# A change to a kernel

A Trainium2 kernel in raw Bass. Each change is traced through the code before it is run; then its result is given, and at the end why.

## The inputs

From the reference program:

~~~python
kernel_name = 'mk_recurrent_d1_jaxref_r4_818ee7'
_drawn_inputs = setup_inputs
def setup_inputs(seed: int=0):
    np.random.seed(seed)
    _w = jnp.asarray
    def _L0_attn_setup():
        import jax, jax.numpy as jnp
        import numpy as np
        THETA_BASE = 10000.0
        def _rope_tables(head_dim, seq_len):
            inv_freq = 1.0 / THETA_BASE ** (jnp.arange(0, head_dim, 2, dtype=jnp.float32) / head_dim)
            pos = jnp.arange(seq_len, dtype=jnp.float32)
            angles = pos[:, None] * inv_freq[None, :]
            angles = jnp.concatenate([angles, angles], axis=1)
            return (jnp.cos(angles), jnp.sin(angles))
        def _apply_rope(x, cos, sin):
            hd = x.shape[-1]
            x1, x2 = (x[..., :hd // 2], x[..., hd // 2:])
            rotated = jnp.concatenate([-x2, x1], axis=-1)
            return x * cos + rotated * sin
        key = jax.random.key(seed)
        ks = jax.random.split(key, 5)
        b, s, d = (2, 512, 256)
        x = jax.random.normal(ks[0], (b, s, d), dtype=jnp.float32)
        scale = 1.0 / np.sqrt(d)
        W_q = jax.random.normal(ks[1], (d, d), dtype=jnp.float32) * scale
        W_k = jax.random.normal(ks[2], (d, d), dtype=jnp.float32) * scale
        W_v = jax.random.normal(ks[3], (d, d), dtype=jnp.float32) * scale
        W_o = jax.random.normal(ks[4], (d, d), dtype=jnp.float32) * scale
        return {'x': x, 'W_q': W_q, 'W_k': W_k, 'W_v': W_v, 'W_o': W_o}
    _L0_attn_in = _L0_attn_setup()
    def _L0_ffn_setup():
        import jax, jax.numpy as jnp
        import numpy as np
        DIM = 256
        MLP_MULT = 4
        NUM_EXPERTS = 8
        EXPERT_HIDDEN = MLP_MULT * DIM // NUM_EXPERTS
        key = jax.random.key(seed)
        k_x, k_r, k_fc, k_pj = jax.random.split(key, 4)
        x = jax.random.normal(k_x, (4, 1024, DIM), dtype=jnp.float32)
        w_router = jax.random.normal(k_r, (NUM_EXPERTS, DIM), dtype=jnp.float32) * (1.0 / np.sqrt(DIM))
        w_fc = jax.random.normal(k_fc, (NUM_EXPERTS, EXPERT_HIDDEN, DIM), dtype=jnp.float32) * (1.0 / np.sqrt(DIM))
        w_proj = jax.random.normal(k_pj, (NUM_EXPERTS, DIM, EXPERT_HIDDEN), dtype=jnp.float32) * (1.0 / np.sqrt(EXPERT_HIDDEN))
        return {'x': x, 'w_router': w_router, 'w_fc': w_fc, 'w_proj': w_proj}
    _L0_ffn_in = _L0_ffn_setup()
    _d = {'L0_attn_x': _L0_attn_in['x'], 'L0_attn_W_q': _L0_attn_in['W_q'], 'L0_attn_W_k': _L0_attn_in['W_k'], 'L0_attn_W_v': _L0_attn_in['W_v'], 'L0_attn_W_o': _L0_attn_in['W_o'], 'L0_ffn_w_router': _L0_ffn_in['w_router'], 'L0_ffn_w_fc': _L0_ffn_in['w_fc'], 'L0_ffn_w_proj': _L0_ffn_in['w_proj']}
    _x0 = _d['L0_attn_x']
    _d['L0_attn_x'] = jax.random.normal(jax.random.fold_in(jax.random.key(seed), 1), (16, 1024, 256), dtype=_x0.dtype)
    del _x0
    return _d
def setup_inputs(seed=0):
    import zlib
    import numpy as np
    out = dict(_drawn_inputs(seed))
    spreads = {}
    factors = {}
    for name, (base, spread) in spreads.items():
        noise = np.random.default_rng([zlib.crc32(name.encode()), seed]).standard_normal(out[name].shape)
        drawn = base * np.exp(spread * noise) if base else spread * noise
        out[name] = jnp.asarray(drawn.astype(out[name].dtype))
    for name, factor in factors.items():
        out[name] = (out[name] * factor).astype(out[name].dtype)
    return out
~~~

## The kernel

This version passes the check below. Parts that the changes do not touch are left out, as marked.

~~~python
from contextlib import ExitStack
import numpy as np
import concourse.bass as bass
from concourse import mybir
F32 = mybir.dt.float32
BF16 = mybir.dt.bfloat16
F32R = mybir.dt.float32r
U32 = mybir.dt.uint32
ALU = mybir.AluOpType
ACT = mybir.ActivationFunctionType
P = 128
B, S, D = 16, 1024, 256
H, HD = 16, 16
E, HID = 8, 128
EPS = 1e-5
GH = 4
NG = H // GH
GW = GH * HD
TOK = 512
SUB = TOK // P
NT = B * S // TOK
TPB = S // TOK
DC = D // P
PARTS = 3
SLOT_Q = (0, 0, 0, 1, 1, 2)
SLOT_K = (0, 1, 2, 0, 1, 0)
KS = len(SLOT_Q) * HD
VW = 2 * HD
VP = HD + 1
V_ROW = GH * VP
LOWEST = -3.0e38
NB = S // P
NS = NT * SUB
V_COLS = NB * V_ROW + VW - VP
KM = KS + PARTS
LOADS = 2 * len(SLOT_Q) + 1
LOAD = 16 * LOADS
BLK = 256
NBLK = B * S // BLK + E
def routing_tables(nc, ctx):
    slot = ctx.enter_context(nc.sbuf_tensor("slot", [P, NS], U32))
    block_expert = ctx.enter_context(nc.sbuf_tensor("block_expert", [P, NBLK], U32))
    return slot, block_expert
XS = 8
def expert_operands(nc, ctx):
    xs_sb = ctx.enter_context(nc.sbuf_tensor("xs_sb", [P, XS, BLK // P, D], F32))
    w_all = ctx.enter_context(nc.sbuf_tensor("w_all", [P, E, DC * HID + D], F32))
    xs_loaded = [ctx.enter_context(nc.semaphore(f"xs_loaded{r}")) for r in range(XS)]
    weights_loaded = ctx.enter_context(nc.semaphore("weights_loaded"))
    return xs_sb, w_all, xs_loaded, weights_loaded
def block_rows(dram, n):
    return dram[n * BLK:(n + 1) * BLK].rearrange("(p s) d -> p (s d)", s=BLK // P)
def constants(nc, ctx):
    ident_f = ctx.enter_context(nc.sbuf_tensor("ident_f", [P, P], F32))
# ... lines 55 to 65 stand in the diff
    dump = ctx.enter_context(nc.sbuf_tensor("dump", [P, 2, S], BF16))
    rows_done = ctx.enter_context(nc.semaphore("rows_done"))
    return row_max, dump, rows_done
def choice(nc, ctx):
    def sb(name, shape, dt=F32):
        return ctx.enter_context(nc.sbuf_tensor(name, shape, dt))
    return (sb("logits", [P, NS, E]), sb("ids_sb", [P, E]), sb("earlier", [P, P], BF16), sb("ones_b", [P, P], BF16),
            sb("lower_e", [P, E, E]), sb("block_start", [P, B * S // BLK]), sb("block_id", [P, NBLK]))
def load_operand(sp, i, parts_dram, v_dram, b, r, q, k, v, loaded):
    if i < 2 * len(SLOT_Q):
        a, slot = divmod(i, len(SLOT_Q))
        dst, part = (q, k)[a], (SLOT_Q, SLOT_K)[a][slot]
        src = parts_dram[:, a, part].rearrange("(b c) (d g h) t -> b g d c (h t)", c=TPB, g=NG, h=GH)[b, r]
        sp.dma_start(dst[slot:KS:len(SLOT_Q)], src).then_inc(loaded, 16)
    else:
        src = v_dram[:, r].rearrange("(b c) p n -> b p c n", c=TPB)[b]
        sp.dma_start(v[:, 0:NB * V_ROW].rearrange("p (c n) -> p c n", c=TPB), src).then_inc(loaded, 16)
def project_phase(nc, ctx, x, w_all, rope, expert_ids, parts_dram, v_dram, xn_dram, first_in, first_max, chosen_from,
                  consts):
    def sb(name, shape, dt=F32):
        return ctx.enter_context(nc.sbuf_tensor(name, shape, dt))
    def bank(name):
        return ctx.enter_context(nc.psum_tensor(name, [P, 512], F32))
    def sem(name):
        return ctx.enter_context(nc.semaphore(name))
    row_max, dump, rows_done = first_max
    logits, ids_sb, earlier, ones_b, lower_e, block_start, block_id = chosen_from
    ident, ident_b, mask = consts
    NQKV = w_all.shape[1]
    XR = 3
    w_all_raw = sb("w_all_raw", [P, DC, NQKV])
    w_all_hl = [sb(f"w_all_{n}", [P, DC, NQKV], F32R) for n in ("hi", "lo")]
    rope_sb = sb("rope_sb", [P, 2, S])
    x_sb = sb("x_sb", [P, XR, SUB, D])
# ... lines 100 to 111 left out
    v_sb = sb("v_sb", [P, 2, NG, SUB, V_ROW])
    parts = sb("parts", [P, 2, 2, PARTS, 2 * TOK], BF16)
    pairs = [ctx.enter_context(nc.psum_tensor(f"ps_{n}", [P, 1024], F32)) for n in ("f", "vr")]
    ps_f, ps_vr = [[pair[:, 512 * i:512 * (i + 1)] for i in range(2)] for pair in pairs]
    ps_qk = [bank(f"ps_qk{i}") for i in range(4)]
    x_loaded = [sem(f"x_loaded{u}") for u in range(XR)]
# ... lines 118 to 122 left out
    consts_ready = sem("consts_ready")
    stats_done = sem("stats_done")
    var_ready = sem("var_ready")
    rstd_ready = sem("rstd_ready")
    shift_ready = sem("shift_ready")
# ... lines 128 to 130 left out
    xT_lo_ready = sem("xT_lo_ready")
    vr_ready = sem("vr_ready")
    logits_ready = sem("logits_ready")
    v_ready = sem("v_ready")
    qk_ready = sem("qk_ready")
    qk_used = sem("qk_used")
    product = sem("product")
    part1_done = sem("part1_done")
    rest_ready = sem("rest_ready")
    part2_done = sem("part2_done")
    part3_done = sem("part3_done")
    parts_stored = [sem(f"parts_stored{u}") for u in range(2)]
# ... lines 143 to 154 stand in the diff
    block = ctx.enter_context(nc.Block())
    @block.sync
    def _(sp):
        def load_x(t):
            sp.dma_start(x_sb[:, t % XR], x[t].rearrange("(s p) d -> p s d", p=P)).then_inc(x_loaded[t % XR], 16)
        def store_xn(t):
            sp.dma_start(xn_dram[t], xn[:, t % 2].rearrange("p s d -> p (s d)")).then_inc(xn_stored[t % 2], 16)
        def store_parts(t):
            u = t % 2
            for a in range(2):
                sp.wait_ge(part3_done, 2 * t + a + 1)
                sp.dma_start(parts_dram[t, a].rearrange("r (k p) t -> p r k t", p=P),
                             parts[:, u, a].rearrange("p r (k t) -> p r k t", k=2)).then_inc(parts_stored[u], 16)
        load_x(0)
        sp.dma_start(w_all_raw[:], w_all.rearrange("(c p) n -> p c n", p=P)).then_inc(w_loaded, 16)
        load_x(1)
        sp.dma_start(rope_sb[:], rope).then_inc(tables_loaded, 16)
        sp.dma_start(ids_sb[:], expert_ids).then_inc(tables_loaded, 16)
        load_x(2)
        sp.wait_ge(xn_ready, SUB)
        store_xn(0)
        load_x(3)
        for t in range(NT):
            u = t % 2
            if t + 1 < NT:
                sp.wait_ge(xn_ready, SUB * (t + 2))
                store_xn(t + 1)
                if t + 4 < NT:
                    load_x(t + 4)
            if t > 0:
                store_parts(t - 1)
            if t == FIRST_GROUP_AT:
                for j in range(TPB):
# ... lines 188 to 194 stand in the diff
        store_parts(NT - 1)
        for u in range(2):
# ... lines 197 to 203 stand in the diff
            u = t % 2
            pool.wait_ge(stats_done, 2 * SUB * (t + 1))
            if t >= 2:
                pool.wait_ge(xn_ready, SUB * (t - 1))
            if t >= 1:
                pool.wait_ge(shift_ready, t)
            nc.gpsimd.tensor_scalar(var_eps[:], mv[:, u, :, 1], EPS, None, ALU.add).then_inc(var_ready, 1)
            nc.gpsimd.tensor_scalar(minus_mean[:], mv[:, u, :, 0], -1.0, None, ALU.mult).then_inc(var_ready, 1)
            pool.wait_ge(var_ready, 2 * t + 2)
            nc.gpsimd.tensor_tensor(rstd[:, u], var_eps[:], minus_half[:], ALU.pow).then_inc(rstd_ready, 1)
            pool.wait_ge(rstd_ready, t + 1)
            nc.gpsimd.tensor_tensor(shift[:, u], minus_mean[:], rstd[:, u], ALU.mult).then_inc(shift_ready, 1)
        nc.gpsimd.memset(ident[:], 0.0).then_inc(consts_zeroed, 1)
        nc.gpsimd.memset(minus_half[:], -0.5).then_inc(consts_zeroed, 1)
        pool.wait_ge(consts_zeroed, 2)
        nc.gpsimd.affine_select(out=ident[:], in_=ident[:], compare_op=ALU.not_equal, fill=1.0, base=0,
                                pattern=[[-1, P]], channel_multiplier=1).then_inc(consts_ready, 1)
        scale(0)
# ... lines 222 to 228 stand in the diff
        nc.gpsimd.memset(lower_e[:], 1.0).then_inc(consts_zeroed, 1)
        pool.wait_ge(consts_zeroed, 6)
        nc.gpsimd.affine_select(out=mask[:, S - P:S], in_=mask[:, S - P:S], compare_op=ALU.is_ge, fill=LOWEST,
                                base=0, pattern=[[-1, P]], channel_multiplier=1).then_inc(consts_ready, 1)
        nc.gpsimd.affine_select(out=ident_b[:], in_=ident_b[:], compare_op=ALU.not_equal, fill=1.0, base=0,
                                pattern=[[-1, P]], channel_multiplier=1).then_inc(consts_ready, 1)
        nc.gpsimd.affine_select(out=earlier[:], in_=earlier[:], compare_op=ALU.is_ge, fill=0.0, base=-1,
                                pattern=[[1, P]], channel_multiplier=-1).then_inc(consts_ready, 1)
        nc.gpsimd.affine_select(out=lower_e[:], in_=lower_e[:], compare_op=ALU.is_ge, fill=0.0, base=-1,
                                pattern=[[1, E], [-1, E]], channel_multiplier=0).then_inc(consts_ready, 1)
        nc.gpsimd.iota(block_start[:], pattern=[[BLK, B * S // BLK]], base=0, channel_multiplier=0,
                       allow_small_or_imprecise_dtypes=True).then_inc(consts_ready, 1)
        nc.gpsimd.iota(block_id[:], pattern=[[1, NBLK]], base=0, channel_multiplier=0,
                       allow_small_or_imprecise_dtypes=True).then_inc(consts_ready, 1)
        def take_rest(m):
            t, a = divmod(m, 2)
            pool.wait_ge(part1_done, m + 1)
            if m >= 2:
                pool.wait_ge(part3_done, m - 1)
            nc.gpsimd.tensor_tensor(rest[:, m % 2], roped[:, m % 2].rearrange("p k t -> p (k t)"),
                                    parts[:, t % 2, a, 0], ALU.subtract).then_inc(rest_ready, 1)
        def part3(m):
            t, a = divmod(m, 2)
            pool.wait_ge(part2_done, m + 1)
# ... lines 253 to 258 stand in the diff
                scale(m // 2 + 2)
            if m >= 2:
                part3(m - 2)
    @block.scalar
    def _(act):
        def apply(t, s):
            u = t % 2
            act.wait_ge(shift_ready, t + 1)
            if t >= 2:
                act.wait_ge(f_ready, SUB * (t - 1))
                act.wait_ge(xn_stored[u], 16 * (t // 2))
            nc.scalar.activation(xn[:, u, s, :], x_sb[:, t % XR, s, :], ACT.Identity,
# ... lines 271 to 277 left out
        def values(n):
# ... lines 279 to 283 left out
            nc.scalar.activation(
                v_sb[:, t % 2, :, s, :].rearrange("p g (h c) -> p g h c", h=GH)[:, :, :, 0:HD],
# ... lines 286 to 309 left out
        act.wait_ge(consts_ready, ONES)
        for m in range(NM + 2):
            t, a = divmod(m, 2)
            if m < NM:
                values(2 * m)
                if t + 1 < NT:
# ... lines 316 to 326 left out
            if a == 1 and t + 2 < NT:
# ... lines 328 to 330 left out
    def _(dve):
        STATS = 2 * SUB
        SCALE = HD ** -0.5
        def ln_stats(t):
            dve.wait_ge(x_loaded[t % XR], 16 * (t // XR + 1))
            if t >= 2:
                dve.wait_ge(shift_ready, t - 1)
            for s in range(SUB):
                nc.vector.bn_stats(stats[:, t % 2, s, :], x_sb[:, t % XR, s, :]).then_inc(stats_done, 1)
# ... lines 340 to 363 left out
        def rotate(m):
# ... lines 365 to 367 left out
            first, second = ps_qk[2 * u], ps_qk[2 * u + 1]
# ... lines 369 to 373 left out
            times(rope_s[:, u, 1], first, sin).then_inc(product, 1)
            times(first[:], first, cos).then_inc(product, 1)
# ... lines 376 to 381 left out
            nc.vector.tensor_tensor(roped[:, u, 0], first[:], rope_s[:, u, 0], ALU.subtract).then_inc(qk_used, 1)
            dve.wait_ge(product, 4 * m + 4)
            nc.vector.tensor_tensor(roped[:, u, 1], second[:], rope_s[:, u, 1], ALU.add).then_inc(qk_used, 1)
        def first_row_item(n):
# ... lines 386 to 392 left out
            nc.vector.tensor_tensor_reduce(out=dump[:, n % 2, 0:width], in0=pairs[n % 2][:, 0:width],
                                           in1=mask[:, S - width:S],
                                           scale=1.0, scalar=LOWEST, op0=ALU.add, op1=ALU.max,
                                           accum_out=row_max[:, i * P // 512, at:at + 1]).then_inc(rows_done, 1)
        for m in range(NM):
            t, a = divmod(m, 2)
            if a == 0 and t + 2 < NT:
                ln_stats(t + 2)
                ln_aggregate(t + 2)
            if a == 1 and t + 1 < NT:
                xT_lo(t + 1)
            rotate(m)
        dve.wait_ge(consts_ready, CONSTS)
# ... lines 406 to 408 left out
    def _(pe):
# ... lines 410 to 437 left out
        pe.wait_ge(consts_ready, IDENT)
        transpose_xn(0, range(SUB))
        pe.wait_ge(w_lo_cut, CUTS)
        for m in range(NM):
# ... lines 442 to 444 left out
            if a == 1 and t + 1 < NT:
                transpose_xn(t + 1, (2, 3))
            heads(m, 0)
            values(2 * m + 1)
            if a == 0 and t + 1 < NT:
                transpose_xn(t + 1, (0, 1))
            heads(m, 1)
        def first_row_item(n):
            i, h = FIRST_ITEMS[n]
            if n >= 2:
                pe.wait_ge(rows_done, n - 1)
            q0 = h * 512 + i * P % 512
            width = (i + 1) * P
            for c in range((width + 511) // 512):
# ... lines 459 to 469 stand in the diff
def attention_phase(nc, ctx, parts_dram, v_dram, ctx_dram, xn_dram, xs_dram, tables, w_fc, w_proj, expert_in, first_in,
                    first_max, chosen_from, consts):
    def sb(name, shape, dt=F32):
        return ctx.enter_context(nc.sbuf_tensor(name, shape, dt))
    def bank(name, width=512):
        return ctx.enter_context(nc.psum_tensor(name, [P, width], F32))
    def sem(name):
        return ctx.enter_context(nc.semaphore(name))
    N = B * NG
    SUBS = NT * SUB
# ... lines 480 to 488 stand in the diff
    xs_sb, w_all, xs_loaded, weights_loaded = expert_in
    _, ident_b, mask = consts
    max_parts = sb("max_parts", [P, HALVES, PARTS, GH * IB], BF16)
    max_rest = sb("max_rest", [P, HALVES, GH * IB])
    max_T = sb("max_T", [PARTS * GH * IB, HALVES, P], BF16)
    PB = 4
    probs = sb("probs", [P, PB, GH, 512])
    ctx_raw = sb("ctx_raw", [P, HALVES, 512])
    xn_sb = sb("xn_sb", [P, 2, SUB, D])
    zeros = sb("zeros", [P, 4 * D])
    ids_low = sb("ids_low", [P, E])
    best = sb("best", [P, SUBS])
# ... lines 501 to 504 left out
    before_sub = sb("before_sub", [P, E, SUBS], BF16)
    exceeds = sb("exceeds", [P, E, B * S // BLK])
    n_blocks = sb("n_blocks", [P, E])
    lower_n = sb("lower_n", [P, E, E])
    first_block = sb("first_block", [P, E])
    end_block = sb("end_block", [P, E])
    first_row = sb("first_row", [P, E])
    past = sb("past", [P, NBLK, E])
    expert = sb("expert", [P, NBLK])
    row_of = sb("row_of", [P, E, SUBS])
    RB = 4
    ps_rows = bank("ps_rows", RB * 512)
    CB = 3
# ... lines 518 to 524 stand in the diff
    counts_ready = sem("counts_ready")
    ranks_ready = sem("ranks_ready")
    max_moved = sem("max_moved")
    max_chain = sem("max_chain")
    max_loaded = [sem(f"max_loaded{c}") for c in range(HALVES)]
    cols_ready = sem("cols_ready")
    exp_done = sem("exp_done")
    masked = sem("masked")
    pv_done = sem("pv_done")
    ctx_copied = sem("ctx_copied")
    ctx_stored = [sem(f"ctx_stored{c}") for c in range(HALVES)]
    xn_loaded = [sem(f"xn_loaded{u}") for u in range(2)]
    scattered = [sem(f"scattered{u}") for u in range(2)]
    zeros_set = sem("zeros_set")
    xs_cleared = sem("xs_cleared")
    STEPS = []
    for c in range(HALVES):
        for j in range(IB * (c + 1)):
            q0 = max(P * j, 512 * c)
            STEPS.append((c, j, q0, 512 * (c + 1) - q0, len([s for s in STEPS if s[5]]), q0 == P * j))
    NS = len(STEPS)
    HALF_END = [IB, NS]
    N_DIAG = NB
# ... lines 548 to 551 left out
    NI = len(ITEMS)
# ... lines 553 to 568 left out
    def events():
        rows, maxima = iter(range(NI)), iter((1, 0))
        steps = iter(range(-1, NS - 1))
        names = {"R": ("row", rows), "M": ("max", maxima), "V": ("values", steps)}
# ... lines 573 to 620 left out
    def groups(eng, body):
        for n in range(N):
            body(n, n % RING, n == 0, n == N - 1)
    block = ctx.enter_context(nc.Block())
    CLEARS = NBLK * BLK // (4 * P)
    CLEAR_GROUPS = 9
    CLEARED = CLEARS // CLEAR_GROUPS
    def subs_scattered(n):
        at = [NT * SUB * max(m - CLEAR_GROUPS, 0) // (N - CLEAR_GROUPS) for m in (n, n + 1)]
# ... lines 630 to 633 left out
    def _(sp):
        def load(b, r):
            for i in range(LOADS):
                load_operand(sp, i, parts_dram, v_dram, b, r, q_st[r], k_st[r], v_st[r], operands_loaded[r])
        def load_max(n, r, c):
            sp.wait_ge(max_moved, 2 * n + c + 1)
            sp.dma_start(q_st[r][KS:KM, c, :], max_T[:, c, :]).then_inc(max_loaded[c], 16)
        def store_ctx(n, b, r, c):
            sp.wait_ge(ctx_copied, 2 * n + c + 1)
            sp.dma_start(ctx_dram[b * TPB + c, r], ctx_raw[:, c]).then_inc(ctx_stored[c], 16)
        def load_xn(t):
            sp.dma_start(xn_sb[:, t % 2].rearrange("p s d -> p (s d)"), xn_dram[t]).then_inc(xn_loaded[t % 2], 16)
# ... lines 646 to 654 stand in the diff
        def group(n, b, r, first, last):
            load_max(n, r, 1)
            r3, b3 = (r + 3) % RING, b + (r + 3) // RING
            if not (isinstance(b3, int) and b3 >= B):
                if not first:
                    sp.wait_ge(pv_done, NS * n)
                load(b3, r3)
            if not first:
                store_ctx(n - 1, b - (1 if r == 0 else 0), (r - 1) % RING, 1)
            if n < CLEAR_GROUPS:
                for i in range(CLEARED // 2):
                    clear_xs(CLEARED * n + i)
            if not last:
                load_max(n + 1, (r + 1) % RING, 0)
# ... lines 669 to 672 left out
            for s in subs_scattered(n):
                t = s // SUB + 2
                if s % SUB == SUB - 1 and t < NT:
# ... lines 676 to 682 left out
            if last:
                for u in range(2):
                    sp.wait_ge(scattered[u], 16 * NT * SUB // 2)
                for m in range(XS):
                    sp.dma_start(xs_sb[:, m].rearrange("p s d -> p (s d)"), block_rows(xs_dram, m))\
                        .then_inc(xs_loaded[m], 16)
        for n in range(N - RING):
            group(n, n // RING, n % RING, n == 0, False)
        for r in range(RING):
            group((B - 1) * RING + r, B - 1, r, False, r == RING - 1)
        store_ctx(N - 1, B - 1, RING - 1, 1)
        for c in range(HALVES):
# ... lines 695 to 707 stand in the diff
                pool.wait_ge(route, CHOICE_DONE)
            for s in subs_scattered(n):
                t, u = s // SUB, s // SUB % 2
                pool.wait_ge(xn_loaded[u], 16 * (t // 2 + 1))
                pool.indirect_dma_start(out=xs_dram[:, :],
                                        out_offset=bass.IndirectOffsetOnAxis(ap=token_row[:, s:s + 1], axis=0),
                                        in_=xn_sb[:, u, s % SUB, :], in_offset=None).then_inc(scattered[u], 16)
        def group(n, r, first, last):
# ... lines 716 to 721 stand in the diff
                    tri = probs[:, k % PB, :, 0:P]
                    nc.gpsimd.affine_select(out=tri, in_=tri, compare_op=ALU.is_ge, fill=0.0, base=0,
                                            pattern=[[0, GH], [1, P]], channel_multiplier=-1).then_inc(masked, 1)
        groups(pool, group)
        for u in range(2):
            pool.wait_ge(scattered[u], 16 * NT * SUB // 2)
    @block.scalar
    def _(act):
        def move_max(n, c, slot, bank):
            act.wait_ge(slot_ready, slot + 1)
            if n > 0:
                act.wait_ge(max_loaded[c], 16 * n)
# ... lines 734 to 740 left out
        def group(n, r, first, last):
            for k, (c, j, q0, w, diag_before, diag) in enumerate(STEPS):
                if not (first and k < PB):
                    act.wait_ge(pv_done, NS * n + k - PB + 1)
                for h in range(GH):
# ... lines 746 to 748 left out
                    if k == 0 and h == GH - 1 and not first:
# ... lines 750 to 758 left out
    def _(dve):
        def row_item(m, t, slot, bank):
# ... lines 761 to 768 left out
            nc.vector.tensor_tensor_reduce(out=dump[:, done % 2, 0:n], in0=ps_rows[:, 512 * bank:512 * bank + n],
                                           in1=mask[:, S - n:S],
# ... lines 771 to 790 left out
        def choose(n, t, bank):
# ... lines 792 to 819 left out
            if (n, t) == COUNTS:
                dve.wait_ge(counts_ready, 1)
                count = ps_rows[:, 512 * bank:512 * bank + E]
                nc.vector.tensor_tensor(exceeds[:], count.unsqueeze(2).broadcast_to((P, E, B * S // BLK)),
                                        block_start[:].unsqueeze(1).broadcast_to((P, E, B * S // BLK)),
# ... lines 825 to 848 left out
            if (n, t) == (6, 7):
                dve.wait_ge(route, 16)
                nc.vector.tensor_tensor(past[:], block_id[:].unsqueeze(2).broadcast_to((P, NBLK, E)),
                                        end_block[:].unsqueeze(1).broadcast_to((P, NBLK, E)),
# ... lines 853 to 867 left out
        def group(n, r, first, last):
# ... lines 869 to 882 left out
    def _(pe):
# ... lines 884 to 890 left out
        def row_item(r, t, slot, bank, before):
            i, h = ITEMS[t]
            banks_free(before)
            q0 = h * 512 + (i % IB) * P
            n = (i + 1) * P
            for c in range((n + 511) // 512):
                w = min(512, n - 512 * c)
                for a in range(0, P, VW):
                    mm = nc.tensor.matmul(ps_rows[a:a + VW, 512 * (bank + c):512 * (bank + c) + w],
                                          q_st[r][0:KS, i // IB, q0 + a:q0 + a + VW],
                                          k_st[r][0:KS, c, h * 512:h * 512 + w], start=True, stop=True,
                                          tile_position=(0, a))
            mm.then_inc(slot_ready, 1)
        def transpose_max(n, c, slot, bank, before):
# ... lines 905 to 908 left out
            for a in range(0, PARTS * GH * IB, VW):
                b = min(a + VW, PARTS * GH * IB)
# ... lines 911 to 930 left out
        def values(n, r, k):
            c, j, q0, w, diag_before, diag = STEPS[k]
            if diag:
                pe.wait_ge(masked, N_DIAG * n + diag_before + 1)
            else:
                pe.wait_ge(exp_done, GH * (NS * n + k + 1))
            if j == 0 and c == 1:
                pe.wait_ge(ctx_copied, 2 * n + 1)
            if j == 0 and c == 0 and not (isinstance(n, int) and n == 0):
                pe.wait_ge(ctx_copied, 2 * n)
            o = q0 - 512 * c
            for h in range(GH):
                mm = nc.tensor.matmul(ps_ctx[VW * h:VW * (h + 1), o:o + w], v_st[r][:, j * V_ROW + VP * h:j * V_ROW + VP * h + VW],
                                      probs[:, k % PB, h, 0:w], start=(j == 0), stop=(j == IB * (c + 1) - 1),
                                      tile_position=(0, VW * h))
# ... lines 946 to 954 stand in the diff
                if j == 0:
                    pe.wait_ge(max_loaded[c], 16 * (n + 1))
                for h in range(GH):
                    if not (first and GH * k + h < CB):
                        pe.wait_ge(exp_done, GH * (NS * n + k) + h - CB + 1)
                    k0 = h * 512 + (j % IB) * P
                    for a in range(0, P, VW):
                        mm = nc.tensor.matmul(ps_cols[(GH * k + h) % CB][a:a + VW, 0:w],
                                              k_st[r][:, j // IB, k0 + a:k0 + a + VW],
                                              q_st[r][:, c, h * 512 + q0 - 512 * c:(h + 1) * 512],
                                              start=True, stop=True, tile_position=(0, a))
                    mm.then_inc(cols_ready, 1)
                    for what, arg in [e[2] for e in in_order(n) if e[:2] == (k, h)]:
# ... lines 968 to 975 left out
                        else:
                            values(n - 1, (r - 1) % RING, NS - 1)
        groups(pe, group)
        values(N - 1, RING - 1, NS - 1)
def expert_output_phase(nc, ctx, xs_dram, expert_in, ident, block_expert, g_dram, x, w_o, ctx_dram, token_row,
                        out):
    def sb(name, shape, dt=F32):
        return ctx.enter_context(nc.sbuf_tensor(name, shape, dt))
    def bank(name):
        return ctx.enter_context(nc.psum_tensor(name, [P, 512], F32))
    def sem(name):
        return ctx.enter_context(nc.semaphore(name))
    RING = 4
    CR, XR = 14, 6
    TS = P // H
    SETS = NT // TS
    SUMS_AT, INVERT_AT, PIECES = 4, 12, 4
    INV_OPS = PIECES + 2 * PARTS - 1
    AHEAD = XR - 2
    LEAD = 2
    BS = BLK // P
    W = SUB * D
    xs_sb, w_all, xs_loaded, weights_loaded = expert_in
    w_sb = sb("w_sb", [P, RING, DC * HID + D])
# ... lines 1000 to 1003 left out
    g_sb = sb("g_sb", [P, RING, BS, D])
# ... lines 1005 to 1007 left out
    c_sb = sb("c_sb", [P, CR, DC, TOK])
    r_sb = sb("r_sb", [P, XR, W])
# ... lines 1010 to 1026 left out
    g_stored = [sem(f"g_stored{r}") for r in range(RING)]
    wo_loaded = sem("wo_loaded")
    c_loaded = [sem(f"c_loaded{r}") for r in range(CR)]
    x_loaded = [sem(f"x_loaded_o{r}") for r in range(XR)]
    sums_loaded = sem("sums_loaded")
    inverted = sem("inverted")
    head_zeroed = sem("head_zeroed")
    head_chosen = sem("head_chosen")
    inv_ready = sem("inv_ready")
    cT_ready = sem("cT_ready")
    gate_loaded = [sem(f"gate_loaded{r}") for r in range(GR)]
    y_ready = sem("y_ready")
    y_used = sem("y_used")
# ... lines 1040 to 1061 stand in the diff
                load_xs(n + XS)
            sp.wait_ge(gated, n + 1)
# ... lines 1064 to 1089 stand in the diff
    def _(pool):
        nc.gpsimd.memset(choose_head[:], 0.0).then_inc(head_zeroed, 1)
        pool.wait_ge(weights_loaded, 16 * (DC + 1))
        for n in range(NBLK):
            if n >= RING:
                pool.wait_ge(g_ready, n - RING + 1)
            e = pool.value_load(block_expert[0:1, n:n + 1], min_val=0, max_val=E - 1)
            nc.gpsimd.tensor_copy(w_sb[:, n % RING, :], w_all[:, bass.DynSlice(e, 1), :].rearrange("p e n -> p (e n)"))\
                .then_inc(weights_picked, 1)
            if n == INVERT_AT:
                pool.wait_ge(head_zeroed, 1)
                by_head = choose_head[:].rearrange("p i (d h) -> p i d h", d=HD)
                nc.gpsimd.affine_select(out=by_head, in_=by_head, compare_op=ALU.not_equal, fill=1.0, base=0,
                                        pattern=[[-H // DC, TS * DC], [0, HD], [-1, H // DC]],
                                        channel_multiplier=1).then_inc(head_chosen, 1)
        for r in range(RING):
            pool.wait_ge(g_stored[r], 16 * NBLK // RING)
        for t in range(NT):
# ... lines 1108 to 1116 left out
    def _(act):
# ... lines 1118 to 1126 left out
                act.wait_ge(g_ready, n - 1)
            nc.scalar.activation(hidden[:, n % 2, :], leaky[:, n % 2, :], ACT.Square).then_inc(hidden_ready, 1)
        def make_gate(n):
            r = n % RING
            act.wait_ge(g_ready, n + 1)
            if n >= RING:
                act.wait_ge(g_stored[r], 16 * (n // RING))
            nc.scalar.activation(g_sb[:, r].rearrange("p s d -> p (s d)"), ps_g[n % 2][:],
                                 ACT.Silu).then_inc(gated, 1)
        for n in range(NBLK + 1):
            if n < NBLK:
                halve(n)
            if n > 0:
# ... lines 1140 to 1145 stand in the diff
            dve.wait_ge(xs_turned, n + 1)
            if n >= 2:
                dve.wait_ge(h_ready, n - 1)
            nc.vector.tensor_copy(xsT[:, n % 2].rearrange("p c t -> p (c t)"), ps_x[n % 2][:]).then_inc(xsT_ready, 1)
        def leak(n):
            dve.wait_ge(halved_ready, n + 1)
            if n >= 2:
                dve.wait_ge(hidden_ready, n - 1)
            nc.vector.tensor_tensor(leaky[:, n % 2, :], ps_h[n % 2][:, 0:BLK], halved[:, n % 2, :],
                                    ALU.max).then_inc(leaky_done, 1)
        def invert(i):
            k, step = divmod(i, INV_OPS)
            inv, part = sums[:, k], inv_parts[:, :, k]
# ... lines 1159 to 1169 left out
        def normalise(t):
            for c in range(DC):
                dve.wait_ge(c_loaded[t % CR], 16 * DC * (t // CR + 1))
# ... lines 1173 to 1175 left out
                nc.vector.tensor_tensor(cT[:, t % 2, c, :], c_sb[:, t % CR, c], ps_inv[t % 2][c][:],
                                        ALU.mult).then_inc(cT_ready, 1)
        for n in range(NBLK + 1):
            if n < NBLK:
# ... lines 1180 to 1185 left out
        for t in range(NT):
            if t + 1 < NT:
                normalise(t + 1)
            u, r = t % 2, t % XR
# ... lines 1190 to 1195 left out
            dve.wait_ge(x_loaded[r], 16 * (t // XR + 1))
            for i in range(2):
                cols = slice(512 * i, 512 * (i + 1))
                dve.wait_ge(y_used, 2 * t + i + 1)
                nc.vector.tensor_tensor(r_sb[:, r, cols], g[:, cols], r_sb[:, r, cols],
                                        ALU.add).then_inc(out_ready, 1)
    @block.tensor
    def _(pe):
# ... lines 1204 to 1212 left out
        def expand(n):
            r = n % RING
# ... lines 1215 to 1222 left out
        def contract(n):
            r = n % RING
# ... lines 1225 to 1231 left out
        def spread_inverse(t):
            k, i = divmod(t, TS)
            for c in range(DC):
                if t >= 2:
                    pe.wait_ge(cT_ready, DC * (t - 2) + c + 1)
# ... lines 1237 to 1240 left out
        def project(t):
            u = t % 2
            pe.wait_ge(cT_ready, DC * (t + 1))
# ... lines 1244 to 1252 left out
        for n in range(NBLK + 2):
            if n < NBLK:
                turn(n)
            if 1 <= n <= NBLK:
# ... lines 1257 to 1262 left out
        pe.wait_ge(xsT_ready, NBLK)
        spread_inverse(0)
        spread_inverse(1)
        pe.wait_ge(leaky_done, NBLK)
        pe.wait_ge(gated, NBLK)
        for t in range(NT):
            project(t)
            if t + 2 < NT:
                spread_inverse(t + 2)
def gated_attention(nc, x, w_all, w_o, w_fc, w_proj, rope, expert_ids, out):
    parts_dram = nc.dram_tensor("parts_dram", (NT, 2, PARTS, D, TOK), BF16, kind="Internal").ap()
    v_dram = nc.dram_tensor("v_dram", (NT, NG, P, SUB * V_ROW), F32, kind="Internal").ap()
    ctx_dram = nc.dram_tensor("ctx_dram", (NT, NG, P, TOK), F32, kind="Internal").ap()
    xn_dram = nc.dram_tensor("xn_dram", (NT, P, SUB * D), F32, kind="Internal").ap()
    xs_dram = nc.dram_tensor("xs_dram", (NBLK * BLK, D), F32, kind="Internal").ap()
    g_dram = nc.dram_tensor("g_dram", (NBLK * BLK, D), F32, kind="Internal").ap()
    x_t = x.rearrange("b (u t) d -> (b u) t d", t=TOK)
    out_t = out.rearrange("b (u t) d -> (b u) t d", t=TOK)
    with ExitStack() as whole:
        token_row, block_expert = routing_tables(nc, whole)
# ... lines 1283 to 1289 stand in the diff
                project_phase(nc, ctx, x_t, w_all, rope, expert_ids, parts_dram, v_dram, xn_dram, first_in, first_max,
                              chosen_from, consts)
            with ExitStack() as ctx:
                attention_phase(nc, ctx, parts_dram, v_dram, ctx_dram, xn_dram, xs_dram, (token_row, block_expert), w_fc,
                                w_proj, expert_in, first_in, first_max, chosen_from, consts)
        with ExitStack() as ctx:
            expert_output_phase(nc, ctx, xs_dram, expert_in, consts[0], block_expert, g_dram, x_t, w_o, ctx_dram,
                                token_row, out_t)
def rope_table():
    inv = (1.0 / np.float32(10000.0) ** (np.arange(0, HD, 2, dtype=np.float32) / np.float32(HD))).astype(np.float32)
    angle = np.arange(S, dtype=np.float32)[:, None] * inv[None, :]
    both = np.stack([np.cos(angle), np.sin(angle)]).transpose(2, 0, 1)
    both = np.broadcast_to(both[:, None], (HD // 2, H, 2, S))
    return np.ascontiguousarray(both.reshape(P, 2, S), dtype=np.float32)
def kernel(**inputs):
# ... lines 1305 to 1307 left out
    def group_columns(w):
        return w.reshape(D, NG, GH, HD).transpose(0, 1, 3, 2).reshape(D, D)
# ... lines 1310 to 1323 left out
    args.append(nc.dram_tensor("out_0_dram", (B, S, D), F32, kind="ExternalOutput").ap())
# ... lines 1325 to 1327 left out
~~~

## The check

Each version is built for the chip and then run in the instruction-level simulator with its race detector on. The run must end, and the outputs must be finite and agree with the reference within bounds. A version can fail by a data race, a semaphore race, a deadlock, NaN or inf, wrong values, a read of memory that it has not written, or a refusal by the build. The simulator fills memory that was never written with NaN and refuses most reads of bytes that still belong to an earlier tile.

## Change 1, to the kernel above

~~~diff
--- before.py
+++ after.py
@@ -55,11 +55,12 @@
     ident_b = ctx.enter_context(nc.sbuf_tensor("ident_b", [P, P], BF16))
     mask = ctx.enter_context(nc.sbuf_tensor("mask", [P, S], F32))
     return ident_f, ident_b, mask
-def first_operands(nc, ctx):
-    q = ctx.enter_context(nc.sbuf_tensor("q_st0", [KM, S // 512, GH * 512], BF16))
-    k = ctx.enter_context(nc.sbuf_tensor("k_st0", [KM, S // 512, GH * 512], BF16))
-    v = ctx.enter_context(nc.sbuf_tensor("v_st0", [P, V_COLS], F32))
-    loaded = ctx.enter_context(nc.semaphore("operands_loaded0"))
+EARLY = 2
+def first_operands(nc, ctx, r):
+    q = ctx.enter_context(nc.sbuf_tensor(f"q_st{r}", [KM, S // 512, GH * 512], BF16))
+    k = ctx.enter_context(nc.sbuf_tensor(f"k_st{r}", [KM, S // 512, GH * 512], BF16))
+    v = ctx.enter_context(nc.sbuf_tensor(f"v_st{r}", [P, V_COLS], F32))
+    loaded = ctx.enter_context(nc.semaphore(f"operands_loaded{r}"))
     return q, k, v, loaded
 def first_maxima(nc, ctx):
     row_max = ctx.enter_context(nc.sbuf_tensor("row_max", [P, S // 512, GH * 512 // P], F32))
@@ -143,12 +144,13 @@
     v_stored = [sem(f"v_stored{u}") for u in range(2)]
     xn_stored = [sem(f"xn_stored{u}") for u in range(2)]
     first_scores = sem("first_scores")
+    first_ones = sem("first_ones")
     FIRST_ITEMS = [(i, h) for i in range(NB) for h in range(GH)]
     def by_group(w, a):
         return w[:, :, a * D:(a + 1) * D].rearrange("p c (g d h) -> p c g d h", g=NG, h=GH)
     def cut_columns(c, a):
         return [w[:, c, a * D:(a + 1) * D].rearrange("p (d g h) -> p g d h", g=NG, h=GH) for w in w_all_hl]
-    IDENT, ONES, CONSTS = 1, 4, 9
+    IDENT, ONES, CONSTS = 1, 3 + EARLY, 8 + EARLY
     CUTS = 2 * DC + 1
     FIRST_GROUP_AT = 10
     NM = 2 * NT
@@ -188,7 +190,8 @@
                     sp.wait_ge(v_stored[j % 2], 16 * (j // 2 + 1))
                     sp.wait_ge(parts_stored[j % 2], 32 * (j // 2 + 1))
             if FIRST_GROUP_AT <= t < FIRST_GROUP_AT + LOADS:
-                load_operand(sp, t - FIRST_GROUP_AT, parts_dram, v_dram, 0, 0, *first_in)
+                for r in range(EARLY):
+                    load_operand(sp, t - FIRST_GROUP_AT, parts_dram, v_dram, 0, r, *first_in[r])
             sp.wait_ge(v_ready, SUB * (t + 1))
             sp.dma_start(v_dram[t].rearrange("g p n -> p g n"),
                          v_sb[:, u].rearrange("p g s n -> p g (s n)")).then_inc(v_stored[u], 16)
@@ -197,7 +200,8 @@
             sp.wait_ge(v_stored[u], 16 * NT // 2)
             sp.wait_ge(parts_stored[u], 32 * NT // 2)
             sp.wait_ge(xn_stored[u], 16 * NT // 2)
-        sp.wait_ge(first_in[3], LOAD)
+        for r in range(EARLY):
+            sp.wait_ge(first_in[r][3], LOAD)
     @block.gpsimd
     def _(pool):
         def scale(t):
@@ -222,7 +226,8 @@
         scale(1)
         nc.gpsimd.memset(v_sb[:], 1.0).then_inc(consts_ready, 1)
         nc.gpsimd.memset(ones_b[:], 1.0).then_inc(consts_ready, 1)
-        nc.gpsimd.memset(first_in[2][:, NB * V_ROW:], 0.0).then_inc(consts_ready, 1)
+        for r in range(EARLY):
+            nc.gpsimd.memset(first_in[r][2][:, NB * V_ROW:], 0.0).then_inc(consts_ready, 1)
         nc.gpsimd.memset(mask[:], 0.0).then_inc(consts_zeroed, 1)
         nc.gpsimd.memset(ident_b[:], 0.0).then_inc(consts_zeroed, 1)
         nc.gpsimd.memset(earlier[:], 1.0).then_inc(consts_zeroed, 1)
@@ -253,6 +258,8 @@
             nc.gpsimd.tensor_tensor(parts[:, t % 2, a, 2], rest[:, m % 2], parts[:, t % 2, a, 1],
                                     ALU.subtract).then_inc(part3_done, 1)
         for m in range(NM + 2):
+            if m == 1:
+                nc.gpsimd.memset(first_in[0][1][KS:KM], 1.0).then_inc(first_ones, 1)
             if 1 <= m <= NM:
                 take_rest(m - 1)
             if m % 2 == 0 and m // 2 + 2 < NT:
@@ -459,11 +466,11 @@
                 w = min(512, width - 512 * c)
                 for a in range(0, P, VW):
                     mm = nc.tensor.matmul(pairs[n % 2][a:a + VW, 512 * c:512 * c + w],
-                                          first_in[0][0:KS, i * P // 512, q0 + a:q0 + a + VW],
-                                          first_in[1][0:KS, c, h * 512:h * 512 + w], start=True, stop=True,
+                                          first_in[0][0][0:KS, i * P // 512, q0 + a:q0 + a + VW],
+                                          first_in[0][1][0:KS, c, h * 512:h * 512 + w], start=True, stop=True,
                                           tile_position=(0, a))
             mm.then_inc(first_scores, 1)
-        pe.wait_ge(first_in[3], LOAD)
+        pe.wait_ge(first_in[0][3], LOAD)
         pe.wait_ge(v_ready, NS)
         for n in range(len(FIRST_ITEMS)):
             first_row_item(n)
@@ -480,9 +487,9 @@
     RING = NG
     HALVES = S // 512
     IB = 512 // P
-    q_st = [first_in[0]] + [sb(f"q_st{r}", [KM, HALVES, GH * 512], BF16) for r in range(1, RING)]
-    k_st = [first_in[1]] + [sb(f"k_st{r}", [KM, HALVES, GH * 512], BF16) for r in range(1, RING)]
-    v_st = [first_in[2]] + [sb(f"v_st{r}", [P, V_COLS]) for r in range(1, RING)]
+    q_st = [first_in[r][0] for r in range(EARLY)] + [sb(f"q_st{r}", [KM, HALVES, GH * 512], BF16) for r in range(EARLY, RING)]
+    k_st = [first_in[r][1] for r in range(EARLY)] + [sb(f"k_st{r}", [KM, HALVES, GH * 512], BF16) for r in range(EARLY, RING)]
+    v_st = [first_in[r][2] for r in range(EARLY)] + [sb(f"v_st{r}", [P, V_COLS]) for r in range(EARLY, RING)]
     row_max, dump, rows_done = first_max
     token_row, block_expert = tables
     logits, ids_sb, earlier, ones_b, lower_e, block_start, block_id = chosen_from
@@ -518,7 +525,7 @@
     ps_cols = [bank(f"ps_cols{i}") for i in range(CB)]
     ps_ctx = bank("ps_ctx")
     ones_set = sem("ones_set")
-    operands_loaded = [first_in[3]] + [sem(f"operands_loaded{r}") for r in range(1, RING)]
+    operands_loaded = [first_in[r][3] for r in range(EARLY)] + [sem(f"operands_loaded{r}") for r in range(EARLY, RING)]
     slot_ready = sem("slot_ready")
     route = sem("route")
     totals_ready = sem("totals_ready")
@@ -646,9 +653,9 @@
         def clear_xs(i):
             sp.dma_start(xs_dram[i * 4 * P:(i + 1) * 4 * P].rearrange("(p a) d -> p (a d)", p=P),
                          zeros[:]).then_inc(xs_cleared, 16)
-        for r in range(1, RING - 1):
+        load_max(0, 0, 0)
+        for r in range(EARLY, RING - 1):
             load(0, r)
-        load_max(0, 0, 0)
         sp.wait_ge(zeros_set, 1)
         for t in range(2):
             load_xn(t)
@@ -695,13 +702,9 @@
             sp.wait_ge(ctx_stored[c], 16 * N)
     @block.gpsimd
     def _(pool):
-        for r in range(RING):
-            nc.gpsimd.memset(k_st[r][KS:KM], 1.0).then_inc(ones_set, 1)
-        pool.wait_ge(ones_set, RING)
-        for r in range(1, RING):
-            nc.gpsimd.memset(v_st[r][:, NB * V_ROW:], 0.0).then_inc(ones_set, 1)
-        pool.wait_ge(ones_set, 2 * RING - 1)
         nc.gpsimd.memset(zeros[:], 0.0).then_inc(zeros_set, 1)
+        for r in range(EARLY, RING):
+            nc.gpsimd.memset(v_st[r][:, NB * V_ROW:], 0.0).then_inc(zeros_set, 1)
         def scatter(n):
             if n == CLEAR_GROUPS:
                 pool.wait_ge(xs_cleared, 16 * CLEARS)
@@ -716,6 +719,8 @@
             for k, (c, j, q0, w, diag_before, diag) in enumerate(STEPS):
                 if k == SCATTER_STEP:
                     scatter(n)
+                    if n + 1 < RING:
+                        nc.gpsimd.memset(k_st[n + 1][KS:KM], 1.0).then_inc(ones_set, 1)
                 if diag:
                     pool.wait_ge(exp_done, GH * (NS * n + k + 1))
                     pool.nop(nofuse=True)
@@ -946,9 +951,11 @@
             mm.then_inc(pv_done, 1)
         pe.wait_ge(operands_loaded[0], LOAD)
         transpose_max(0, 0, *FIRST_ROWS["max", 0])
-        pe.wait_ge(ones_set, 2 * RING - 1)
+        pe.wait_ge(zeros_set, 1 + RING - EARLY)
         def group(n, r, first, last):
             r1 = (r + 1) % RING
+            if 0 < n < RING:
+                pe.wait_ge(ones_set, n)
             if not last:
                 pe.wait_ge(operands_loaded[r1], LOAD * ((n + 1) // RING + 1))
             for k, (c, j, q0, w, diag_before, diag) in enumerate(STEPS):
@@ -1040,22 +1047,22 @@
     out_ready = sem("out_ready")
     out_stored = [sem(f"out_stored{r}") for r in range(XR)]
     block = ctx.enter_context(nc.Block())
+    def load_ctx(eng, t):
+        rows = ctx_dram[t].rearrange("g (h e) t -> (g h) e t", h=GH)
+        for c in range(DC):
+            eng.dma_start(c_sb[:, t % CR, c], rows[c * H // DC:(c + 1) * H // DC, 0:HD].rearrange("h e t -> e h t"))\
+                .then_inc(c_loaded[t % CR], 16)
+    def load_x(eng, t):
+        eng.dma_start(r_sb[:, t % XR].rearrange("p (s d) -> p s d", s=SUB),
+                     x[t].rearrange("(s p) d -> p s d", p=P)).then_inc(x_loaded[t % XR], 16)
     @block.sync
     def _(sp):
         def load_xs(n):
             sp.dma_start(xs_sb[:, n % XS].rearrange("p s d -> p (s d)"), block_rows(xs_dram, n))\
                 .then_inc(xs_loaded[n % XS], 16)
-        def load_ctx(t):
-            rows = ctx_dram[t].rearrange("g (h e) t -> (g h) e t", h=GH)
-            for c in range(DC):
-                sp.dma_start(c_sb[:, t % CR, c], rows[c * H // DC:(c + 1) * H // DC, 0:HD].rearrange("h e t -> e h t"))\
-                    .then_inc(c_loaded[t % CR], 16)
         def load_sums():
             rows = ctx_dram.rearrange("(k i) g (h e) t -> (i g h) k e t", i=TS, h=GH)
             sp.dma_start(sums, rows[:, :, HD]).then_inc(sums_loaded, 16)
-        def load_x(t):
-            sp.dma_start(r_sb[:, t % XR].rearrange("p (s d) -> p s d", s=SUB),
-                         x[t].rearrange("(s p) d -> p s d", p=P)).then_inc(x_loaded[t % XR], 16)
         for n in range(NBLK):
             if n + XS < NBLK:
                 sp.wait_ge(xs_turned, n + 1)
@@ -1064,26 +1071,18 @@
             sp.dma_start(block_rows(g_dram, n), g_sb[:, n % RING].rearrange("p s d -> p (s d)"))\
                 .then_inc(g_stored[n % RING], 16)
             if n % 4 == 3 and n // 4 < CR:
-                load_ctx(n // 4)
+                load_ctx(sp, n // 4)
             if n == SUMS_AT:
                 load_sums()
             if n == 8:
                 for c in range(DC):
                     sp.dma_start(w_o_sb[:, c], w_o.rearrange("(c h e) n -> c e h n", c=DC, e=HD)[c]).then_inc(wo_loaded, 16)
             if n >= NBLK // 2 and n % 4 == 1 and (n - NBLK // 2) // 4 < XR:
-                load_x((n - NBLK // 2) // 4)
+                load_x(sp, (n - NBLK // 2) // 4)
         for t in range(NT):
-            n = t + CR
-            if n < NT:
-                sp.wait_ge(cT_ready, DC * (t + 1))
-                load_ctx(n)
             sp.wait_ge(out_ready, 2 * (t + 1))
             sp.dma_start(out[t].rearrange("(s p) d -> p s d", p=P),
                          r_sb[:, t % XR].rearrange("p (s d) -> p s d", s=SUB)).then_inc(out_stored[t % XR], 16)
-            n = t + AHEAD
-            if XR <= n < NT:
-                sp.wait_ge(out_stored[n % XR], 16 * (n // XR))
-                load_x(n)
         for r in range(XR):
             sp.wait_ge(out_stored[r], 16 * len(range(r, NT, XR)))
     @block.gpsimd
@@ -1140,6 +1139,15 @@
                 make_gate(n - 1)
             if n < NBLK:
                 square(n)
+        for t in range(NT):
+            n = t + CR
+            if n < NT:
+                act.wait_ge(cT_ready, DC * (t + 1))
+                load_ctx(act, n)
+            n = t + AHEAD
+            if XR <= n < NT:
+                act.wait_ge(out_stored[n % XR], 16 * (n // XR))
+                load_x(act, n)
     @block.vector
     def _(dve):
         def copy_x(n):
@@ -1283,7 +1291,7 @@
         consts = constants(nc, whole)
         expert_in = expert_operands(nc, whole)
         with ExitStack() as first:
-            first_in = first_operands(nc, first)
+            first_in = [first_operands(nc, first, r) for r in range(EARLY)]
             first_max = first_maxima(nc, first)
             chosen_from = choice(nc, first)
             with ExitStack() as ctx:
~~~

### Trace

1. Hunks in order.
- `first_operands` takes `r`; `EARLY = 2`; two sets of `q_st`, `k_st`, `v_st`, `operands_loaded` now live through both phases.
- New semaphore `first_ones`; `ONES` 4→5, `CONSTS` 9→10.
- SP in project: loads ring slots 0 and 1 of batch 0, and waits `LOAD` on each at the end.
- Pool in project: two tail memsets on `consts_ready`; a ones memset of `k_st0[KS:KM]` at `m == 1`.
- PE in project: re-indexing only.
- Attention: lists built from `first_in`; `load_max(0,0,0)` moved before `load(0, 2)`.
- Pool in attention: `zeros` memset and two `v_st` tail memsets all increment `zeros_set`; ones memsets for slots 1 to 3 move into groups 0 to 2.
- PE in attention: waits `zeros_set >= 3`, and `ones_set >= n` in groups 1 to 3.
- Expert phase: `load_ctx` and `load_x` take an engine; the refills of the tail loop move from SP to ACT.

2. Space in the project phase. One more set is 2·2048·2 = 8192 B for q, 8192 B for k, and `V_COLS` = 8·68+15 = 559 floats = 2236 B for v: 18,620 B per partition. Printed residents: `xs_sb` 16,384, `w_all` 16,384, constants about 4,900, first set 18,620, `dump` 4096, `logits` 4096, `rope_sb` 8192, `x_sb` 12,288, `v_sb` 8704, `parts` 24,576, three weight tiles of 2·`NQKV`·4 B each. Lines 100 to 111 hold more and are left out, so the total cannot be formed. Attention-phase space is unchanged.

3. `consts_ready`. Pool order: `ident` (1), `v_sb` (2), `ones_b` (3), two tails (4, 5), four selects and two iotas (6 to 11). Old sequence: 1, 2, 3, 4, then 5 to 10. That gives ten against `CONSTS = 9`; with one more increment both move by one, 11 against 10, so the last iota `block_id` stays outside the count in both versions and is read only in the attention block. `ONES = 5` ends at the second tail memset, followed by the `pool.wait_ge(consts_zeroed, 6)` before increment 6. The shift is consistent.

4. Early loads. `LOADS` = 13; t runs 10 to 22, below `NT` = 32. The source for `r = 1` is batch 0, tiles 0 and 1, which the `t == FIRST_GROUP_AT` waits on `v_stored` and `parts_stored` cover for all groups. Each slot has its own semaphore, reaching 13·16 = 208 = `LOAD`. The DMAs write partitions below `KS` = 96 and v columns below 544; the memsets write partitions 96 to 98 and columns from 544. These are disjoint, and `first_row_item` reads only `0:KS`.

5. `operands_loaded[1]`. Group 0 waits `LOAD * (1 // 4 + 1)` = 208, already met from the project phase. `load(0, 2)` gives slot 2 its 208; group 0 loads slot 3; group 2 loads slot 1 of batch 1, raising it to 416, which PE group 4 awaits (5 // 4 + 1 = 2). Counts agree.

6. Ones rows of k. Slot 0 is written in project at `m == 1`; nothing waits on `first_ones`, and the first reader (`k_st[r][:, ...]` in the column matmul) is in the next block, so only the block boundary orders it directly. For slot n+1 the memset is issued in Pool group n and PE group n+1 waits `ones_set >= n+1`: 1, 2, 3. In group n PE touches slot n+1 only through `row_item`, on `0:KS`. Could two increments be confused? The next memset lies one group later, behind `exp_done` waits of group n+1 (provided `SCATTER_STEP` > 0, left out), which need PE past its wait. No cycle either: Pool group n needs only PE group n.

7. v tails. `values` for j = 7, h = 3 reads from 7·68+51 = 527 to 559, so it reads the tail. Slots 0 and 1 are zeroed in project; slots 2 and 3 are covered by `pe.wait_ge(zeros_set, 1 + RING - EARLY)` = 3, the full count of the three memsets. That wait is sound.

8. `sp.wait_ge(zeros_set, 1)` is unchanged. Before, `zeros_set` had one incrementer, the `zeros` memset. Now Pool issues three memsets back to back with no wait between them:
`memset(zeros[:], 0.0).then_inc(zeros_set, 1)`, then `memset(v_st[2][:, 544:])` and `memset(v_st[3][:, 544:])`, each `.then_inc(zeros_set, 1)`.
SP relies on the value 1 meaning that `zeros` is written, since `clear_xs` in group 0 reads `zeros[:]`. Must the first increment be that of `zeros`? The Trainium skill, "GPSIMD Engine Reference", states that consecutive Pool instructions are no barrier between cores, that each core moves on when its share is done, and that write completion means the data has landed. It gives no in-order completion across Pool instructions. `zeros` is 1024 floats per partition, each tail 15. The removed block had `pool.wait_ge(ones_set, RING)` and `pool.wait_ge(ones_set, 2 * RING - 1)`, both full counts, and kept `zeros_set` apart; those are gone. So whether the wait for 1 of 3 can be met by different increments is left open here, and no printed Pool wait fences it. The wait itself comes before the DMA read of `zeros`.

9. Against step 8: each core works through its queue in order, so all eight cores finishing a tail implies they issued their share of `zeros`. That is order per core, not a stated completion order. Partial waits on multi-increment Pool semaphores elsewhere (`ONES`, `consts_zeroed`, `var_ready`) are each fenced by a Pool wait at that count or before the next increment; this one has no fence.

10. Expert tail on ACT. DMA from ACT is a plain HWDGE copy, legal. `load_ctx(act, t+14)` overwrites `c_sb[t % 14]` after `cT_ready >= 2(t+1)`, which marks `normalise(t)` done; t runs 0 to 17. `load_x(act, n)` for n = 6 to 31 waits `out_stored[n % 6] >= 16·(n // 6)`: n = 6 needs store 0 (16), n = 31 needs slot 1 at 80, store 25. The next store on that slot needs `x_loaded` from this load, so the wait is unambiguous. Cycle check at t = 2: ACT needs `cT_ready >= 6` and store 0; DVE gives `normalise(2)` in its trip 1 and `out_ready` 2 in trip 0, using x tiles 0 to 5 loaded at n = 37 to 57. ACT's `gated` increments all precede the loop. All ACT loads are awaited by DVE. Whether ACT had other tail work is settled by the diff context: none is shown.

11. Weighing. No certain data fault, deadlock or wrong value appears. The project-phase space is open and would be met at build, but growth of 18.6 KB cannot be shown to overflow. The one unclosed place is `sp.wait_ge(zeros_set, 1)` against three unfenced increments, reached at the start of the attention phase on every run. The forecast is a semaphore race there, with a pass as the alternative if Pool increments count as ordered.

Verdict before the run: it fails with a semaphore race (chance of passing: 40 in 100).

### Result

The version failed with a data race.

~~~text
RaceCondition: Serialization hazard (Pool instruction with Q7 core 6 writing SBUF partitions 96-111 then Pool instruction with Q7 core 0 writing SBUF partitions 96-111): the earlier instruction is Pool instruction #34 and engine Pool is only synchronized with Pool instructions through #33 when the current instruction issues; two Q7 cores both reading, or both writing, the same 16 SBUF partitions at the same time can corrupt data and hang the Pool engine (seen on trn2 hardware). Make the Pool engine wait for the earlier instruction's completion before it issues the current one.
Earlier instruction:
I-431 :  PL TensorTensor wait:S[rstd_ready]>=3 out=[dt.float32@shift_set:[[8, 128], [1, 4]]] in=[dt.float32@minus_mean_set:[[4, 128], [1, 4]], dt.float32@rstd_set:[[8, 128], [1, 4]]] op=AluOpType.mult  update:S[shift_ready]++1
Current instruction:
I-432 :  PL Memset out=[dt.bfloat16@k_st0_set+393216:[[4096, 3], [1, 4096]]] mode=Const constant=16256  update:S[first_ones]++1
~~~

## Trying a fix

The current instruction is change 1's memset of `k_st0[KS:KM]` at `m == 1`. It starts at partition 96, so core 0 writes there. The earlier one is the `shift` multiply of `scale(2)`, issued at `m == 0`; its core 6 writes partitions 96-111. Pool has waited for `rstd_ready` 3, but not for `shift_ready` 3. `take_rest(0)` follows with cores counted from partition 0, so the memset needs a wait on both sides. The moved memsets of `k_st[n + 1][KS:KM]` have the same slip beside the `affine_select` on `probs`: Pool must await `masked` at `N_DIAG * n + diag_before` and then `ones_set` at `n + 1`. Pool should also await the three `zeros_set` memsets, and step 8's SP wait should count all three.

~~~diff
--- before.py
+++ after.py
@@ -260,5 +260,7 @@
         for m in range(NM + 2):
             if m == 1:
+                pool.wait_ge(shift_ready, 3)
                 nc.gpsimd.memset(first_in[0][1][KS:KM], 1.0).then_inc(first_ones, 1)
+                pool.wait_ge(first_ones, 1)
             if 1 <= m <= NM:
                 take_rest(m - 1)
@@ -657,5 +659,5 @@
         for r in range(EARLY, RING - 1):
             load(0, r)
-        sp.wait_ge(zeros_set, 1)
+        sp.wait_ge(zeros_set, 1 + RING - EARLY)
         for t in range(2):
             load_xn(t)
@@ -706,4 +708,5 @@
         for r in range(EARLY, RING):
             nc.gpsimd.memset(v_st[r][:, NB * V_ROW:], 0.0).then_inc(zeros_set, 1)
+        pool.wait_ge(zeros_set, 1 + RING - EARLY)
         def scatter(n):
             if n == CLEAR_GROUPS:
@@ -721,5 +724,7 @@
                     scatter(n)
                     if n + 1 < RING:
+                        pool.wait_ge(masked, N_DIAG * n + diag_before)
                         nc.gpsimd.memset(k_st[n + 1][KS:KM], 1.0).then_inc(ones_set, 1)
+                        pool.wait_ge(ones_set, n + 1)
                 if diag:
                     pool.wait_ge(exp_done, GH * (NS * n + k + 1))
~~~

Each memset that starts at partition 96 now stands between waits for the Pool compute before it and for itself, so no two cores meet on partitions 96-111. Every added Pool wait counts increments that Pool has already issued, so none can deadlock. `subs_scattered(n)` is empty for n below 3, so no scatter intervenes. What remains is a wait for 0 if `SCATTER_STEP` were 0, which is unlikely, and a second fault hidden in the later phases. Chance of passing: 85 in 100.

The patched version passed the check.

The pass confirms the waits round the memsets that start at partition 96, though not on a chip. They cure the fault and give up Pool overlap there. The attention and `zeros_set` hunks were not tested alone; Pool's own `zeros_set` wait is spare if `SCATTER_STEP` is above 0, since `masked` then implies PE's wait. The emptiness of `subs_scattered(n)` rests partly on left-out lines. `CONSTS`, 10 of 11 increments, remains an unfenced partial wait that could be raised.

## Why change 1 failed

The rule comes from the message: two Q7 cores must not both write, or both read, the same 16 partitions at once, even in different tensors. On trn2 this has been seen to corrupt data and hang the engine; whether the cores meet depends on timing. Before the change, these memsets opened the attention Pool stream, after the block boundary, and `pool.wait_ge(ones_set, RING)` followed them.

The trace in hindsight. Step 6 visited the faulty memset and closed it on its reader alone: "nothing waits on `first_ones`", "so only the block boundary orders it". It looked only at accesses to the same bytes and never at the Pool neighbours, although `scale(2)` ends just before and `KS:KM` = 96:99 does not start at partition 0.

Step 8 quoted the removed `pool.wait_ge(ones_set, RING)` but read it only as a full count, not as the fence between the 96:99 memsets and the 128-partition memsets.

Step 9 is incomplete in saying that partial Pool waits elsewhere are "each fenced": the three it names are, but it leaves out `CONSTS`. Step 3 had counted `CONSTS = 9` against ten increments, with no Pool wait between the two iotas, in the passing kernel. An unfenced partial wait had therefore already passed the check.

Step 11 is false in calling `sp.wait_ge(zeros_set, 1)` "The one unclosed place". The verdict was right that the version fails, but wrong about the kind of fault and its place. The patched version raised that wait to the full count together with the other waits, so its pass does not show whether the partial wait was a fault. The counts in steps 3, 5, 7 and 10 recount correctly.

To carry over. When a Pool instruction on a slice whose start partition differs from that of its Pool neighbours, like `[KS:KM]` at 96, is moved among them, count the cores of each from its own start partition. Where different cores would both read, or both write, the same 16 partitions, check that Pool waits for the earlier instruction's completion before it issues the later one, on either side of the slice and even where the tensors differ. A removed Pool self-wait beside such an instruction should be read as a possible fence.
